# A change to a kernel

A Trainium2 kernel in Tile for eight cores. Each change is traced through the code before it is run; then its result is given, and at the end why.

## The reference

~~~python
import numpy as np
import jax
import jax.numpy as jnp
def _softmax(x, axis=-1):
    return jax.nn.softmax(x, axis=axis)
def _gelu(x):
    return jax.nn.gelu(x, approximate=True)
def _silu(x):
    return jax.nn.silu(x)
def _sigmoid(x):
    return jax.nn.sigmoid(x)
def _layernorm(x, axis=-1, eps=1e-05):
    m = jnp.mean(x, axis=axis, keepdims=True)
    v = jnp.var(x, axis=axis, keepdims=True)
    return (x - m) / jnp.sqrt(v + eps)
def _scatter_add(tgt, idx, src, axis=0):
    return tgt.at[idx].add(src)
def _segment_sum(src, seg, n):
    return jax.ops.segment_sum(src, seg, n)
kernel_name = 'mk_rec_standalone_d1_rec_r8_8dce69'
def setup_float32(seed: int=0):
    np.random.seed(seed)
    _w = jnp.asarray
    def _rec_inputs():
        import jax
        import jax.numpy as jnp
        _rk = jax.random.key(0)
        r_inputs = -0.000520686 + 1.00062 * jax.random.normal(jax.random.fold_in(_rk, 1), (512, 32, 32), jnp.float32)
        return r_inputs
    r_inputs = _rec_inputs()
    def _L0_rec_setup():
        import jax, jax.numpy as jnp
        import numpy as np
        B, N, K = (256, 32, 32)
        CIN_SIZE = [128, 128]
        key = jax.random.key(0)
        k1, k2, k3 = jax.random.split(key, 3)
        inputs = jax.random.normal(k1, (B, N, K), dtype=jnp.float32)
        W0 = jax.random.normal(k2, (N * N, CIN_SIZE[0]), dtype=jnp.float32) * 0.04
        W1 = jax.random.normal(k3, (N * CIN_SIZE[0], CIN_SIZE[1]), dtype=jnp.float32) * 0.02
        return {'inputs': inputs, 'W0': W0, 'W1': W1}
    _L0_rec_all = _L0_rec_setup()
    _L0_rec_in = {k: v for k, v in _L0_rec_all.items() if k in ('W0', 'W1')}
    del _L0_rec_all
    return {'r_inputs': r_inputs, 'L0_rec_W0': _L0_rec_in['W0'], 'L0_rec_W1': _L0_rec_in['W1']}
def reference_float32(r_inputs, L0_rec_W0, L0_rec_W1):
    import jax
    import jax.numpy as jnp
    def _L0_rec_ref(inputs, W0, W1):
        import jax, jax.numpy as jnp
        import numpy as np
        B, N, K = (256, 32, 32)
        CIN_SIZE = [128, 128]
        b, n, k = inputs.shape
        x = inputs
        res = []
        for W in (W0, W1):
            prev = x.shape[1]
            z = jnp.einsum('bhd,bmd->bhmd', inputs, x).reshape(b, n * prev, k)
            x = jnp.einsum('bpd,pj->bjd', z, W)
            res.append(x)
        out = jnp.sum(jnp.concatenate(res, axis=1), axis=-1)
        return out
    y = _L0_rec_ref(r_inputs, L0_rec_W0, L0_rec_W1)
    return y
_drawn_inputs = setup_float32
def setup_float32(seed=0):
    import zlib
    import numpy as np
    out = dict(_drawn_inputs(seed))
    spreads = {}
    factors = {}
    for name, (base, spread) in spreads.items():
        noise = np.random.default_rng([zlib.crc32(name.encode()), seed]).standard_normal(out[name].shape)
        drawn = base * np.exp(spread * noise) if base else spread * noise
        out[name] = jnp.asarray(drawn.astype(out[name].dtype))
    for name, factor in factors.items():
        out[name] = (out[name] * factor).astype(out[name].dtype)
    return out
def setup_inputs():
    return {k: jnp.asarray(v).astype(jnp.bfloat16) for k, v in setup_float32(0).items()}
def reference(**inputs):
    out = reference_float32(**{k: v.astype(jnp.float32) for k, v in inputs.items()})
    return jax.tree.map(lambda v: v.astype(jnp.bfloat16), out)
~~~

## The kernel

This version passes the check below.

~~~python
import ml_dtypes
import numpy as np
from concourse import mybir
BF = mybir.dt.bfloat16
F32 = mybir.dt.float32
SQ = mybir.ActivationFunctionType.Square
MUL = mybir.AluOpType.mult
ADD = mybir.AluOpType.add
CP = mybir.ActivationFunctionType.Copy
ENG = mybir.EngineType
def input_shard_spec():
    return {"r_inputs": (("core_a", "core_b", "hbm"), None, None)}
def _pair(c, h, s4):
    s = 1 + 8 * s4 + c
    return (h, h + s) if h + s <= 31 else (h + 1, h + s - 32)
def _constants():
    e = np.zeros((32, 4, 128), np.float32)
    for c in range(4):
        for h in range(31):
            for s4 in range(4):
                for q in _pair(c, h, s4):
                    e[q, c, 4 * h + s4] = 1
    e4 = np.tile(e.reshape(32, 512), (4, 1))
    a = -np.concatenate([e4[:, 128 * c:128 * c + 128].T for c in range(4)], axis=1)
    ident = np.eye(128, dtype=np.float32)
    irep = np.zeros((128, 128), np.float32)
    irep[:32] = 2 * np.tile(np.eye(32), (1, 4))
    return e4, np.concatenate([irep, a, ident], axis=1)
def kernel(tc, ins, outs):
    nc = tc.nc
    x, w0, w1, out = ins["r_inputs"], ins["L0_rec_W0"], ins["L0_rec_W1"], outs[0]
    e_d, a_d = (
        nc.inline_tensor(v.astype(ml_dtypes.bfloat16), name=n)
        for v, n in zip(_constants(), ("pair_sel", "diag_sel"))
    )
    with (
        tc.sbuf_pool(name="sb", bufs=1) as sb,
        tc.psum_pool(name="yps", bufs=1) as yps,
    ):
        xp = [sb.tile([128, n, 32], BF, name=f"xp{i}") for i, n in enumerate((4, 4, 8))]
        xsq = sb.tile([128, 16, 32], BF, name="xsq")
        xtf = sb.tile([128, 2112], BF, name="xtf")
        xta = xtf[:].rearrange("p (g f h) -> p g f h", g=16, f=4)
        dum = sb.tile([128, 512], BF, name="dum")
        dact = sb.tile([128, 1], F32, name="dact")
        k1 = sb.tile([128, 512], BF, name="k1")
        pc = sb.tile([128, 144], BF, name="pc")
        k2 = sb.tile([128, 768], BF, name="k2")
        wab = sb.tile([128, 8, 128], BF, name="wab")
        wd = sb.tile([128, 128], BF, name="wd")
        w1s = sb.tile([128, 32, 128], BF, name="w1s")
        ws = sb.tile([128, 4, 128], BF, name="ws")
        xt = sb.tile([128, 16, 32], BF, name="xt")
        dsel = sb.tile([128, 4, 128], BF, name="dsel")
        ssb = sb.tile([128, 33, 64], BF, name="ssb")
        mine = [sb.tile([n, 2, 128], BF, name=f"mine{n}") for n in (48, 16)]
        every = [sb.tile([n, 8, 256], BF, name=f"every{n}") for n in (48, 16)]
        e4 = k1[:].rearrange("p (c m) -> p c m", c=4)
        irep, ac, ident = k2[:, 0:128], k2[:, 128:640].rearrange("p (c m) -> p c m", c=4), k2[:, 640:768]
        ssv = ssb[:].rearrange("p h (t f r) -> p h t f r", t=4, f=4)
        def xu(t):
            return xp[t][:] if t < 2 else xp[2][:, 4 * t - 8:4 * t - 4]
        xv = x[:, :, :].rearrange("(g r) h d -> (r h) g d", r=4)
        nc.sync.dma_start(out=k1[:], in_=e_d[:, :])
        nc.sync.dma_start(out=xp[0][:], in_=xv[:, 0:4])
        nc.sync.dma_start(out=wab[0:124], in_=w0[1:1024, :].rearrange("(h r) j -> h r j", r=33)[:, 0:32, :].rearrange("h (s c) j -> h s (c j)", s=4))
        nc.sync.dma_start(out=xp[1][:], in_=xv[:, 4:8])
        nc.sync.dma_start(out=k2[:], in_=a_d[:, :])
        nc.sync.dma_start(out=xp[2][:], in_=xv[:, 8:16])
        nc.sync.dma_start(out=wd[0:32], in_=w0[0:1024:33, :])
        for i in range(7):
            h = slice(32 * i // 7, 32 * (i + 1) // 7)
            nc.sync.dma_start(out=w1s[:, h], in_=w1[:, :].rearrange("(h m) j -> m h j", m=128)[:, h])
        zs = {}
        def bank(k, shape):
            return yps.tile(shape, F32, name=f"y{k}", tag=f"y{k}")
        def e_mm(t, banks):
            ys = [bank(k, [128, 4, 4, 32]) for k in banks]
            for c in range(4):
                for r in range(4):
                    p = slice(32 * r, 32 * r + 32)
                    nc.tensor.matmul(ys[r][:, c], lhsT=e4[p, c], rhs=xu(t)[p], start=True, stop=True)
            return ys
        def e_out(t, ys, r):
            g = 4 * t + r
            zs[g] = sb.tile([128, 4, 128], BF, name="z", tag=f"z{r}", bufs=3)
            nc.scalar.activation(zs[g][:], ys[r][:].rearrange("p c f d -> p c (f d)"), SQ)
        def e_side(t, ys, r):
            g = 4 * t + r
            zs[g] = sb.tile([128, 4, 128], BF, name="z", tag=f"z{r}", bufs=3)
            yc = sb.tile([128, 4, 128], BF, name="yc", tag="yc", bufs=2)
            nc.vector.tensor_copy(out=yc[:], in_=ys[r][:].rearrange("p c f d -> p c (f d)"))
            nc.gpsimd.tensor_tensor(out=zs[g][:], in0=yc[:], in1=yc[:], op=MUL)
        x1p, x1s, sp = {}, {}, {}
        def main(gs, k):
            x1p[gs] = bank(k, [128, len(gs), 128])
            for i, g in enumerate(gs):
                for c in range(4):
                    nc.tensor.matmul(x1p[gs][:, i], lhsT=zs[g][:, c], rhs=ws[:, c], start=i == 0 and c == 0, stop=False, skip_group_check=True)
        def rest(gs):
            for i, g in enumerate(gs):
                t, r = divmod(g, 4)
                nc.tensor.matmul(x1p[gs][:, i], lhsT=xsq[:, 4 * t:4 * t + 4].rearrange("p f d -> p (f d)"), rhs=dsel[:, r], start=False, stop=True, skip_group_check=True)
        def x1_out(gs, act=False):
            x1s[gs] = sb.tile([128, len(gs), 128], BF, name="x1s", tag="x1s", bufs=4)
            if act:
                nc.scalar.activation(x1s[gs][:], x1p[gs][:], CP, scale=0.5)
            else:
                nc.vector.tensor_scalar(out=x1s[gs][:], in0=x1p[gs][:], scalar1=0.5, scalar2=None, op0=MUL)
        def s_mm(gs, k, n=1):
            sp[gs] = bank(k, [128, len(gs), 4, 33])
            w = 128 // n
            for i, g in enumerate(gs):
                for m in range(0, 128, w):
                    nc.tensor.matmul(sp[gs][m:m + w, i].rearrange("p a b -> p (a b)"), lhsT=x1s[gs][:, i, m:m + w], rhs=xta[:, g].rearrange("p a b -> p (a b)"), start=True, stop=True)
        def s_out(gs, act=False):
            t, r = divmod(gs[0], 4)
            (nc.scalar.copy if act else nc.vector.tensor_copy)(ssv[:, :, t, :, r:r + len(gs)].rearrange("p h f r -> p r f h"), sp[gs][:])
        def final_linear(b, n, k):
            w, o = 128 // n, bank(k, [128, 128 // n])
            for k in range(n):
                nc.tensor.matmul(o[w * k:w * k + b.stop - b.start], lhsT=ssb[:, 32, b], rhs=ident[:, w * k:w * k + w], start=True, stop=True)
            return o, o
        def final(b, n, ops, hs):
            w = 128 // n
            for h in hs:
                for k in range(n):
                    nc.tensor.matmul(ops[2 * k // n][w * k:w * k + b.stop - b.start], lhsT=ssb[:, h, b], rhs=w1s[:, h, w * k:w * k + w], start=h == 0, stop=h == 31)
        def final_out(mine, i, b, n, ops, eng=None):
            w = 128 // n
            for k in range(n):
                (eng or (nc.vector.tensor_copy if 2 * k < n else nc.scalar.copy))(mine[:, i, w * k:w * k + w], ops[2 * k // n][w * k:w * k + b.stop - b.start])
        def transpose(ts, k):
            tp = bank(k, [128, len(ts), 128])
            for i, t in enumerate(ts):
                nc.tensor.matmul(tp[:, i], lhsT=xu(t).rearrange("p f d -> p (f d)"), rhs=ident, start=True, stop=True)
            return tp
        def turn(ts, tp):
            nc.vector.tensor_copy(out=xt[:, 4 * ts[0]:4 * ts[-1] + 4].rearrange("p a b -> p (a b)"), in_=tp[:].rearrange("p a b -> p (a b)"))
        def spread(gs, f):
            p = slice(32 * f, 32 * f + 32)
            nc.gpsimd.tensor_copy(out=xta[p, gs, f, 0:32], in_=xt[p, gs])
        def square(gs, src):
            nc.vector.tensor_tensor(out=xsq[:, gs], in0=src[:], in1=src[:], op=MUL)
        def e_step(t, banks):
            ys = e_mm(t, banks)
            for r in range(4):
                e_out(t, ys, r)
        def warm(n, k, cols=512):
            w = bank(k, [128, cols])
            for _ in range(n):
                nc.tensor.matmul(w[:], lhsT=dum[:, 0:128], rhs=dum[:, 0:cols], start=True, stop=True)
        def d_out(r, act=False):
            p = slice(32 * r, 32 * r + 32)
            (nc.scalar.copy if act else nc.vector.tensor_copy)(dsel[p, r], dps[p])
        with tc.manual_schedule(engines={ENG.PE, ENG.DVE, ENG.Pool, ENG.Activation}):
            nc.vector.memset(dact[:], 0.0)
            nc.scalar.activation(dact[:], dact[:], SQ)
            nc.vector.memset(pc[:], 0.0)
            nc.vector.memset(dum[:], 0.0)
            for base in (3, -121):
                nc.gpsimd.affine_select(out=pc[:], in_=pc[:], pattern=[[4, 36], [31, 4]], compare_op=mybir.AluOpType.not_equal, fill=1.0, base=base, channel_multiplier=-1)
            nc.vector.memset(xtf[:].bitcast(F32), 0.0)
            nc.vector.memset(ws[96:128], 0.0)
            nc.vector.memset(wd[32:64], 0.0)
            nc.vector.memset(wd[64:128], 0.0)
            nc.scalar.copy(dsel[:].rearrange("p a b -> p (a b)"), dum[:])
            for f in range(4):
                nc.gpsimd.memset(xta[32 * f:32 * f + 32, :, f, 32:33], 1.0)
            U = [(2 * u, 2 * u + 1) for u in range(7)] + [(14,), (15,)]
            warm(66, 4, 32)
            square(slice(0, 4), xp[0])
            ys = e_mm(0, (0, 1, 2, 3))
            for r in range(3):
                e_out(0, ys, r)
            e_side(0, ys, 3)
            warm(18, 5, 32)
            wps = [bank(k, [128, 2, 128]) for k in (4, 5)]
            for c in range(4):
                nc.tensor.matmul(wps[c // 2][:, c % 2], lhsT=pc[0:124, 4 * c:4 * c + 128], rhs=wab[0:124, 7 - c], start=True, stop=True)
            square(slice(4, 8), xp[1])
            for i in range(2):
                c = slice(2 * i, 2 * i + 2)
                nc.vector.tensor_tensor(out=ws[0:124, c], in0=wps[i][0:124], in1=wab[0:124, c], op=ADD)
            e_step(1, (0, 6, 7, 3))
            square(slice(8, 16), xp[2])
            tp = transpose((0, 1), 1)
            turn((0, 1), tp)
            dps = bank(5, [128, 128])
            for c in range(4):
                nc.tensor.matmul(dps[:], lhsT=ac[:, c], rhs=ws[:, c], start=c == 0, stop=False)
            nc.tensor.matmul(dps[:], lhsT=irep, rhs=wd[:], start=False, stop=True)
            for r in range(4):
                d_out(r)
            for f in range(4):
                spread(slice(0, 8), f)
            main(U[0], 2)
            tp = transpose((2, 3), 1)
            turn((2, 3), tp)
            for f in range(4):
                spread(slice(8, 16), f)
            main(U[1], 4)
            rest(U[0])
            x1_out(U[0])
            rest(U[1])
            e_step(2, (0, 6, 7, 5))
            x1_out(U[1])
            main(U[2], 1)
            rest(U[2])
            s_mm(U[0], 3)
            x1_out(U[2])
            s_out(U[0])
            main(U[3], 2)
            rest(U[3])
            s_mm(U[1], 4)
            x1_out(U[3])
            s_out(U[1])
            main(U[4], 1)
            rest(U[4])
            e_step(3, (0, 6, 3, 7))
            x1_out(U[4])
            main(U[5], 5)
            rest(U[5])
            x1_out(U[5])
            s_mm(U[2], 2)
            s_out(U[2])
            s_mm(U[3], 4)
            s_out(U[3])
            s_mm(U[4], 0)
            main(U[6], 1)
            rest(U[6])
            x1_out(U[6])
            s_out(U[4], True)
            s_mm(U[5], 5)
            s_out(U[5])
            main(U[7], 6)
            rest(U[7])
            x1_out(U[7], True)
            main(U[8], 3)
            rest(U[8])
            x1_out(U[8], True)
            s_mm(U[6], 2)
            s_out(U[6], True)
            s_mm(U[7], 4)
            s_out(U[7])
            ops = final_linear(slice(0, 48), 2, 6)
            final_out(mine[0], 0, slice(0, 48), 2, ops, nc.vector.tensor_copy)
            ops = [bank(k, [128, 64]) for k in (7, 0)]
            final(slice(0, 48), 2, ops, range(0, 12))
            s_mm(U[8], 1, 2)
            s_out(U[8], True)
            final(slice(0, 48), 2, ops, range(12, 32))
            final_out(mine[0], 1, slice(0, 48), 2, ops)
            lin = final_linear(slice(48, 64), 4, 2)
            final_out(mine[1], 0, slice(48, 64), 4, lin, nc.vector.tensor_copy)
            ops = [bank(k, [128, 32]) for k in (5, 3)]
            final(slice(48, 64), 4, ops, range(32))
            final_out(mine[1], 1, slice(48, 64), 4, ops)
        with tc.collective(replica_groups=[list(range(8))], shared_outs=[e[:] for e in every], sems=2) as cc:
            for i in range(2):
                cc.remote_dma_broadcast_einops(every[i][:], mine[i][:].rearrange("p a b -> p (a b)"), remote_sem=cc.sems[i], repeat="R p f -> S p R f")
            for i in range(2):
                cc.wait_inc(cc.sems[i], 16, acquire=[every[i][:]])
        rows = out[:, :].rearrange("(r p) f -> p r f", r=8)
        nc.sync.dma_start(out=rows[0:48], in_=every[0][:])
        nc.sync.dma_start(out=rows[48:64], in_=every[1][:])
~~~

## The check

Each version is built for the chip and then run in the instruction-level simulator with its race detector on. The run must end, and the outputs must be finite and agree with the reference within bounds. A version can fail by a data race, a semaphore race, a deadlock, NaN or inf, wrong values, a read of memory that it has not written, or a refusal by the build. The simulator fills memory that was never written with NaN and refuses most reads of bytes that still belong to an earlier tile. Tile gives a tile its slot at its first write; tiles of one tag take their slots in the order in which the code first writes them, while other ready work may be reordered; a deadlock over slots is found when the kernel is built. The race detector takes semaphore waits and drains, with what follows from them, as order. Queue order serves between TensorE's matmuls and transposes, except in the row-tile case below; on another engine it does not order a compute instruction's write after an earlier compute instruction's read, whatever the distance. It also counts as data races, when nothing orders them, two engines on one PSUM bank and 32-partition quadrant, reads included; two matmuls from different row tiles of one tiling mode into one bank and quadrant; and two Pool instructions in which different Q7 cores both read or both write the same 16 partitions, the cores being counted from each operand's start partition. A wait on an engine's compute instruction covers its earlier compute instructions. Most reads of SBUF or PSUM bytes last written under another tensor's name are refused, padding included.

## Change 1, to the kernel above

~~~diff
--- before.py
+++ after.py
@@ -51,6 +51,7 @@
         w1s = sb.tile([128, 32, 128], BF, name="w1s")
         ws = sb.tile([128, 4, 128], BF, name="ws")
         xt = sb.tile([128, 16, 32], BF, name="xt")
+        d4 = sb.tile([128, 128], BF, name="d4")
         dsel = sb.tile([128, 4, 128], BF, name="dsel")
         ssb = sb.tile([128, 33, 64], BF, name="ssb")
         mine = [sb.tile([n, 2, 128], BF, name=f"mine{n}") for n in (48, 16)]
@@ -74,12 +75,16 @@
         zs = {}
         def bank(k, shape):
             return yps.tile(shape, F32, name=f"y{k}", tag=f"y{k}")
-        def e_mm(t, banks):
+        def e_mm(t, banks, rests=()):
             ys = [bank(k, [128, 4, 4, 32]) for k in banks]
+            for gs in rests:
+                rest_tile(gs, 0)
             for c in range(4):
                 for r in range(4):
                     p = slice(32 * r, 32 * r + 32)
                     nc.tensor.matmul(ys[r][:, c], lhsT=e4[p, c], rhs=xu(t)[p], start=True, stop=True)
+            for gs in rests:
+                rest_tile(gs, 1)
             return ys
         def e_out(t, ys, r):
             g = 4 * t + r
@@ -101,6 +106,10 @@
             for i, g in enumerate(gs):
                 t, r = divmod(g, 4)
                 nc.tensor.matmul(x1p[gs][:, i], lhsT=xsq[:, 4 * t:4 * t + 4].rearrange("p f d -> p (f d)"), rhs=dsel[:, r], start=False, stop=True, skip_group_check=True)
+        def rest_tile(gs, i):
+            t, r = divmod(gs[i], 4)
+            p = slice(32 * r, 32 * r + 32)
+            nc.tensor.matmul(x1p[gs][:, i], lhsT=xsq[p, 4 * t:4 * t + 4].rearrange("p f d -> p (f d)"), rhs=d4[p], start=False, stop=True, skip_group_check=True)
         def x1_out(gs, act=False):
             x1s[gs] = sb.tile([128, len(gs), 128], BF, name="x1s", tag="x1s", bufs=4)
             if act:
@@ -142,17 +151,17 @@
             nc.gpsimd.tensor_copy(out=xta[p, gs, f, 0:32], in_=xt[p, gs])
         def square(gs, src):
             nc.vector.tensor_tensor(out=xsq[:, gs], in0=src[:], in1=src[:], op=MUL)
-        def e_step(t, banks):
-            ys = e_mm(t, banks)
+        def e_step(t, banks, rests=()):
+            ys = e_mm(t, banks, rests)
             for r in range(4):
                 e_out(t, ys, r)
         def warm(n, k, cols=512):
             w = bank(k, [128, cols])
             for _ in range(n):
                 nc.tensor.matmul(w[:], lhsT=dum[:, 0:128], rhs=dum[:, 0:cols], start=True, stop=True)
-        def d_out(r, act=False):
+        def d_out(r):
             p = slice(32 * r, 32 * r + 32)
-            (nc.scalar.copy if act else nc.vector.tensor_copy)(dsel[p, r], dps[p])
+            nc.vector.tensor_copy(out=dsel[p, r], in_=d4[p])
         with tc.manual_schedule(engines={ENG.PE, ENG.DVE, ENG.Pool, ENG.Activation}):
             nc.vector.memset(dact[:], 0.0)
             nc.scalar.activation(dact[:], dact[:], SQ)
@@ -190,6 +199,7 @@
             for c in range(4):
                 nc.tensor.matmul(dps[:], lhsT=ac[:, c], rhs=ws[:, c], start=c == 0, stop=False)
             nc.tensor.matmul(dps[:], lhsT=irep, rhs=wd[:], start=False, stop=True)
+            nc.vector.tensor_copy(out=d4[:], in_=dps[:])
             for r in range(4):
                 d_out(r)
             for f in range(4):
@@ -200,10 +210,8 @@
             for f in range(4):
                 spread(slice(8, 16), f)
             main(U[1], 4)
-            rest(U[0])
+            e_step(2, (0, 6, 7, 5), (U[0], U[1]))
             x1_out(U[0])
-            rest(U[1])
-            e_step(2, (0, 6, 7, 5))
             x1_out(U[1])
             main(U[2], 1)
             rest(U[2])
@@ -211,13 +219,11 @@
             x1_out(U[2])
             s_out(U[0])
             main(U[3], 2)
-            rest(U[3])
             s_mm(U[1], 4)
-            x1_out(U[3])
             s_out(U[1])
             main(U[4], 1)
-            rest(U[4])
-            e_step(3, (0, 6, 3, 7))
+            e_step(3, (0, 6, 3, 7), (U[3], U[4]))
+            x1_out(U[3])
             x1_out(U[4])
             main(U[5], 5)
             rest(U[5])
~~~

### Trace

1. The hunks, in order.
 - `d4`, a new [128,128] BF tile in SBUF (256 bytes per partition).
 - `e_mm` gains `rests`. It issues `rest_tile(gs, 0)` before its 16 E matmuls and `rest_tile(gs, 1)` after them.
 - `rest_tile(gs, i)`: one matmul over the 32 partitions of block r, `rhs=d4[p]`, into `x1p[gs][:, i]`.
 - `e_step` passes `rests` on.
 - `d_out` copies SBUF to SBUF, from `d4[p]` to `dsel[p, r]`, on DVE only.
 - One DVE copy `d4 <- dps` goes before the `d_out` loop.
 - `rest(U[0])` and `rest(U[1])` go; `e_step(2, (0, 6, 7, 5), (U[0], U[1]))` takes their work, on x1p banks 2 and 4.
 - `rest(U[3])` and `rest(U[4])` go; `e_step(3, (0, 6, 3, 7), (U[3], U[4]))` takes their work, on x1p banks 2 and 1. `x1_out(U[3])` moves behind it.

2. Is `d4` written before it is read, with the right values? `nc.vector.tensor_copy(out=d4[:], in_=dps[:])` follows the stop matmul on bank 5 and fills all 128 partitions. Both `d_out` and `rest_tile` read it later under that name, so Tile derives the waits. Before, `dsel[p, r]` was the bf16 copy of `dps[p]`; it is the same rounding now. The remaining zeros of `dsel` come from `nc.scalar.copy(dsel..., dum...)`, untouched.

3. Is the reduced contraction the same sum? `rest` contracted 128 rows of `xsq` with `dsel[:, r]`, which is zero outside block r. `rest_tile` contracts rows 32r to 32r+31 with `d4[p]`.
 - g=0: r=0, rows 0-31.
 - g=1: r=1, rows 32-63.
 - g=6: r=2, rows 64-95.
 - g=9: t=2, r=1, rows 32-63 and `xsq[:, 8:12]`.
 The terms are equal. lhsT is [32,128] and rhs [32,128], both starting on the same quadrant, so the operands are legal.

4. Do the accumulate bits survive? `main` uses `start` only for i=0, c=0, which clears the bank's bits; the other seven add, or overwrite on first touch. After `main`, both column halves of the tile are set, so `rest_tile` with `start=False` adds. The E matmuls with `start=True` between them go to banks 0, 6, 7, 5 or 0, 6, 3, 7, none of which is bank 2, 4 or 1. Values hold.

5. Slots and deadlock. Step 2's E tile in bank 5 follows `dps`, whose only reader is now the `d4` copy, long before. Bank 3 for step 3 follows `s_mm(U[0], 3)`, read by `s_out(U[0])`, issued earlier on DVE. Bank 1 for `main(U[4], 1)` needs `x1_out(U[2])`, which precedes it. Bank 2 passes from U[3] to `s_mm(U[2], 2)` after `x1_out(U[3])`. The x1s tag has four slots: U[4] takes the slot of U[0], released by `s_mm(U[0], 3)`; U[5] takes that of U[1], released by `s_mm(U[1], 4)`. DVE runs s_out(U0), s_out(U1), x1_out(U3), x1_out(U4), while PE runs main U3, s_mm U1, main U4, step 3. No cycle appears. The z tags have three slots; step 3 reuses those of t=0, read by mains U0 and U1 earlier.

6. Which row tiles write which banks? Matmuls with K=32 at partition 32r run in row tile r. Within a step, the E matmuls keep each row tile in its own bank: `ys[r][:, c]`. With `(U[0], U[1])` the sequence is:
 - rest_tile(U0,0): row tile 0, bank 2, columns 0-127.
 - rest_tile(U1,0): g=2, row tile 2, bank 4.
 - E: c=0..3 by r=0..3, 16 matmuls in banks 0, 6, 7, 5.
 - rest_tile(U0,1): g=1, row tile 1, bank 2, columns 128-255.
 - rest_tile(U1,1): g=3, row tile 3, bank 4.
 So bank 2 gets row tiles 0 and 1, and bank 4 gets row tiles 2 and 3, all with M=128 and therefore on all four quadrants. Disjoint columns do not help: the Trainium skill's PSUM page reports that two TensorE writes from different row tiles of one mode into one bank and quadrant raise the collision or give silently wrong sums.

7. Does something order rest_tile(U0,0) before rest_tile(U0,1)? Queue order is taken between TensorE instructions except across row tiles, and this pair crosses. Tile gives two TensorE writes to one tile queue order only, with no semaphore. The remaining hope is a wait among the 16 E matmuls that itself follows rest_tile(U0,0). Bank 0 waits for ACT's `e_out` of t=1, r=0; banks 6 and 7 for r=1 and r=2; bank 5 for the DVE `d4` copy. Each of those depends on PE work before rest_tile(U0,0), so none carries it. No full-array matmul lies between either; every one of the 18 is in the 32-row mode. Each row tile's own chain is ordered, but tile 0's chain never meets tile 1's.

8. Could the 16 matmuls serve as distance? The TensorE page states that matmuls start and end in program order, so on silicon the pair is probably far apart in time. The check, however, excepts row tiles from queue order and asks for waits or drains. Whether the detector treats a distant pair as ordered is not shown by a printed line.

9. Step 3 repeats it: U[3]=(6,7) puts row tiles 2 and 3 in bank 2; U[4]=(8,9) puts row tiles 0 and 1 in bank 1. Banks 0, 6, 7 wait for `e_out` of t=2 and bank 3 for `s_out(U[0])`; both precede the new pair's first half. The same gap remains.

10. Main against rest_tile in bank 2: full-array mode against 32-row mode, so not one tiling mode. `main(U[2], 1)` after step 2 goes to another bank.

11. Weighing: data, slots, bits and order across engines hold. The pair on bank 2, row tiles 0 and 1, has only queue order, which does not serve there; it would be met first, in step 2. The forecast is a data race by PSUM bank, with the spacing of 16 matmuls as the one doubt.

Verdict before the run: it fails with a data race (chance of passing: 30 in 100).

### Result

The version failed with a data race.

~~~text
concourse.bass_interp.WorkerRaceCondition: Worker process crashed during simulation: 1 (exit code 1), 2 (exit code 1), 3 (exit code 1), 4 (exit code 1), 5 (exit code 1), 6 (exit code 1), 7 (exit code 1), 8 (exit code 1)
Worker 1 raised bass_rust.PsumBankConflict: PSUM bank conflict (core 0): PE WRITE(y2_331) and the earlier PE WRITE(y2_331) both use PSUM bank 3, partitions 0-31, and nothing orders them: the earlier instruction is PE instruction #292 and engine PE is only synchronized with PE instructions through #254. PSUM collision: two Tensor Engine matmuls from different row tiles (stationary operands at SBUF partitions 0 and 32, tiling mode 32x128) write the same PSUM bank quadrant (partitions 0-127 and 0-127) without ordering. The PE array runs different row tiles of one tiling mode concurrently; on trn2 [cut]
Prior Instruction I-361 :  PE Matmult wait:S[DVE_88]>=15 out=[dt.float32@y2_331_set:[[256, 128], [1, 128]]] in=[dt.bfloat16@d4_115_set:[[128, 32], [1, 128]], dt.bfloat16@xsq_103_set:[[512, 32], [1, 128]]] start_tensor_calc=False stop_tensor_calc=True tile_size=(32, 128) tile_position=(0, 0) ldweights=False  layer=timed_kernel
Current Instruction I-379 :  PE Matmult out=[dt.float32@y2_331_set+128:[[256, 128], [1, 128]]] in=[dt.bfloat16@d4_115_set+4096:[[128, 32], [1, 128]], dt.bfloat16@xsq_103_set+16384:[[512, 32], [1, 128]]] start_tensor_calc=False stop_tensor_calc=True tile_size=(32, 128) tile_position=(32, 0) ldweights=False  update:S[PE_88]++1 layer=timed_kernel
Prior Instruction Traceback:
File "kernel.py", line 213, in kernel
e_step(2, (0, 6, 7, 5), (U[0], U[1]))
File "kernel.py", line 155, in e_step
ys = e_mm(t, banks, rests)
File "kernel.py", line 81, in e_mm
rest_tile(gs, 0)
File "kernel.py", l
~~~

## Trying a fix

Steps 6 and 7 found it: `rest_tile(U[0], 0)`, PE #292 (I-361, row tile 0), and `rest_tile(U[0], 1)`, I-379 (row tile 1), share `y2_331`, with PE synchronized only through #254. One half must leave the 32-row mode; that mends bank 4 and step 9's pairs too.

~~~diff
--- before.py
+++ after.py
@@ -85,5 +85,5 @@
                     nc.tensor.matmul(ys[r][:, c], lhsT=e4[p, c], rhs=xu(t)[p], start=True, stop=True)
             for gs in rests:
-                rest_tile(gs, 1)
+                rest(gs, 1)
             return ys
         def e_out(t, ys, r):
@@ -103,6 +103,6 @@
                 for c in range(4):
                     nc.tensor.matmul(x1p[gs][:, i], lhsT=zs[g][:, c], rhs=ws[:, c], start=i == 0 and c == 0, stop=False, skip_group_check=True)
-        def rest(gs):
-            for i, g in enumerate(gs):
+        def rest(gs, first=0):
+            for i, g in list(enumerate(gs))[first:]:
                 t, r = divmod(g, 4)
                 nc.tensor.matmul(x1p[gs][:, i], lhsT=xsq[:, 4 * t:4 * t + 4].rearrange("p f d -> p (f d)"), rhs=dsel[:, r], start=False, stop=True, skip_group_check=True)
~~~

Each x1p bank now gets one 32-row matmul; its second half contracts all 128 rows with `dsel`, whose zeros leave the same sum. The check objects to row tiles of one mode, and `main` before `rest_tile` drew no message. Banks, slots and instruction counts stay. The risks are a full-array write after a row-tile write in one bank, and a later fault not yet reached; both look small. Chance of passing: 88 in 100.

The patched version passed the check.

The run confirms that the patch clears the check; it was not run on a chip. It cures the fault: g=1, 3, 7 and 9 go full-array, so no two row tiles of one mode write one x1p tile; the patch adds no wait between the halves. It gives up 32-row contraction for four of eight moved writes. "Each x1p bank now gets one 32-row matmul" holds for `U[0]`, `U[1]`, `U[3]` and `U[4]` alone; "must leave the 32-row mode" is too strong, since a wait would serve.

## Why change 1 failed

The rule is in the stated check and the PSUM page: different row tiles of one tiling mode need ordering within a bank and quadrant, and TensorE queue order does not serve across them. Before the change, `rest` was a full 128-row contraction with `dsel[:, r]`, and within each step each E row tile kept its own bank.

The page makes the hazard real on a chip. Whether a chip overlaps this pair, with 17 matmuls between them, was not run.

The trace in hindsight. Steps 6 and 7 decided it.

One false count: step 7's "every one of the 18" for the matmuls between. 17 lie between each pair: one other `rest_tile` and 16 E matmuls, as I-361 to I-379 also fits.

The result settles step 8's doubt about the detector: distance is not taken as order. Step 8's "probably far apart in time" on silicon is a guess, not run. Step 9's repeat in `e_step(3, ...)` was not reached; the patched version removes it with the same call.

To carry over. When full-array matmuls into a shared PSUM bank are narrowed to 32-row ones, list the row tile and the quadrants of every writer of that bank. Two different row tiles of one tiling mode that write the same quadrant there need a wait or a drain between them, and 32-row matmuls between them in the queue are neither.
